# A change to a kernel

A Trainium2 kernel in raw Bass. Each change is traced through the code before it is run; then its result is given, and at the end why.

## The inputs

From the reference program:

~~~python
kernel_name = 'mk_dlrm_tower_d1_rec_r8_ca6f78'
~~~

The reference program's inputs, by name, type and shape:

~~~text
r_dense_features: float32 [2048, 128]
ids: int32 [2048, 26]
tbl_0: float32 [1000, 128]
tbl_1: float32 [12500, 128]
tbl_2: float32 [1250, 128]
tbl_3: float32 [125000, 128]
tbl_4: float32 [1250, 128]
tbl_5: float32 [1250, 128]
tbl_6: float32 [1250, 128]
tbl_7: float32 [1000, 128]
tbl_8: float32 [1000, 128]
tbl_9: float32 [12500, 128]
tbl_10: float32 [1000, 128]
tbl_11: float32 [1250, 128]
tbl_12: float32 [1250, 128]
tbl_13: float32 [1250, 128]
tbl_14: float32 [1250, 128]
tbl_15: float32 [1000, 128]
tbl_16: float32 [1250, 128]
tbl_17: float32 [12500, 128]
tbl_18: float32 [12500, 128]
tbl_19: float32 [1250, 128]
tbl_20: float32 [1250, 128]
tbl_21: float32 [1250, 128]
tbl_22: float32 [1000, 128]
tbl_23: float32 [1000, 128]
tbl_24: float32 [1250, 128]
tbl_25: float32 [1250, 128]
W_top1: float32 [607, 512]
b_top1: float32 [512]
W_top2: float32 [512, 256]
b_top2: float32 [256]
W_top3: float32 [256, 1]
~~~

## The kernel

This version passes the check below.

~~~python
from contextlib import ExitStack
import concourse.bass as bass
from concourse import mybir
F32 = mybir.dt.float32
F32R = mybir.dt.float32r
I32 = mybir.dt.int32
ALU = mybir.AluOpType
ACT = mybir.ActivationFunctionType
P = 128
D = 128
QUAD = 32
J = P // QUAD
BANK = 512
BLOCK = 4
E_RING = 10
X_SLOTS = 2
HOT_RING = 4
GATHER_GROUP = 4
HOT_TABLES = [7, 7, 7, 7]
ONE_HOT_ROWS = 1000
ALONE = 0
GROUPS = [4, 4, 4, 4]
def runs(positions):
    out = []
    for i, x in enumerate(positions):
        if out and x == out[-1][1] + out[-1][2]:
            out[-1][2] += 1
        else:
            out.append([i, x, 1])
    return out
def dlrm_kernel(nc, dense, ids, id_columns, tables, w1, b1, w2, b2, w3, out):
    B = dense.shape[0]
    TILES = B // P
    F = len(tables)
    V = F + 1
    PAIRS = V * (V - 1) // 2
    N1, N2 = w2.shape
    M1, M2 = N1 // P, N2 // P
    CH = 3
    PC = PAIRS // CH
    assert PC * CH == PAIRS and PC <= P and sum(GROUPS) == TILES and B == P * TILES
    hot = [f for f in range(F) if tables[f].shape[0] == ONE_HOT_ROWS]
    KR = 125
    KC = ONE_HOT_ROWS // KR
    NH = max(HOT_TABLES)
    BLOCKS = TILES // BLOCK
    assert len(hot) >= NH == HOT_TABLES[0] and len(HOT_TABLES) == BLOCKS
    units = [(n, i) for n in range(BLOCKS) for i in range(HOT_TABLES[n])]
    units_to = [sum(HOT_TABLES[:n]) for n in range(BLOCKS + 1)]
    UNITS = len(units)
    FIRST = units_to[1]
    members = []
    for t in range(TILES):
        arrive = [0] + [f + 1 for f in range(F) if f not in hot[:HOT_TABLES[t // BLOCK]]]
        members.append([arrive[g:g + GATHER_GROUP] for g in range(0, len(arrive), GATHER_GROUP)])
    group_at = [sum(len(m) for m in members[:t]) for t in range(TILES)]
    ring_rows = [0] * E_RING
    gathers_by = []
    for k, m in enumerate(m for tile in members for m in tile):
        ring_rows[k % E_RING] += len(m) - (0 in m)
        gathers_by.append(ring_rows[k % E_RING])
    XW = P * V
    PAD = QUAD - V
    first_pair = [g * (V - 1) - g * (g - 1) // 2 for g in range(V)]
    g_first = [sum(GROUPS[:g]) for g in range(len(GROUPS))]
    g_last = [g_first[g] + GROUPS[g] - 1 for g in range(len(GROUPS))]
    group_of = [g for g, w in enumerate(GROUPS) for _ in range(w)]
    STEPS = UNITS * KC
    def steps_before(t):
        n, k = divmod(t, BLOCK)
        here, then = units_to[min(n + 1, BLOCKS)] * KC, units_to[min(n + 2, BLOCKS)] * KC
        return here + (then - here) * k // BLOCK
    BURSTS = 4
    FILLS = [range(r, min(r + J, V - 1)) for r in range(0, V - 1, J)]
    rows_of = lambda g: [("rows", g, r) for r in FILLS]
    pairs_of = lambda g: [("pairs", g, c) for c in range(CH)]
    layer1_of = lambda g: [("layer1", g, m) for m in range(M1)]
    layer2_of = lambda g: [("layer2", g, m) for m in range(M2)]
    layer3_of = lambda g: [("layer3", g, 0)]
    after = {(t, i): [] for t in range(TILES) for i in range(BURSTS)}
    before = {t: [] for t in range(TILES + 1)}
    for g, e in enumerate(g_last):
        left = TILES - 1 - e
        if left >= 4:
            after[e + 1, 0] += rows_of(g)[:4]
            after[e + 1, 1] += rows_of(g)[4:]
            after[e + 1, 2] += pairs_of(g)[:1]
            after[e + 1, 3] += pairs_of(g)[1:]
            if left > 4:
                places = [(e + 2, 0), (e + 2, 2), (e + 3, 0), (e + 3, 2), (e + 4, 0), (e + 4, 2), (e + 5, 3)]
            else:
                places = [(e + 2, 0), (e + 2, 1), (e + 2, 2), (e + 2, 3), (e + 3, 1), (e + 3, 2), (e + 3, 3)]
            for place, part in zip(places, layer1_of(g) + layer2_of(g) + layer3_of(g)):
                after[place].append(part)
        else:
            before[e + 1] += rows_of(g) + pairs_of(g) + layer1_of(g) + layer2_of(g) + layer3_of(g)
    def mixed(picks, others):
        out = []
        for n, piece in enumerate(others):
            out += [piece] + picks[len(picks) * n // len(others):len(picks) * (n + 1) // len(others)]
        return out if others else list(picks)
    def steps_after(t, i):
        s0, s1 = steps_before(t), steps_before(t + 1)
        return min(s1, s0 - (-(s1 - s0) // BURSTS) * (i + 1))
    def between(t, i):
        picks = [("pick", t, s) for s in range(steps_after(t, i - 1), steps_after(t, i))]
        turns = [("turn", t + 1, g) for g in range(2 * i, 2 * i + 2)
                 if t + 1 < TILES - ALONE and g < len(members[t + 1])]
        return mixed(picks, mixed(after[t, i], turns))
    def at_first():
        out = []
        for s in range(steps_before(0)):
            out.append(("pick", 0, s))
            out += [("turn", 0, g) for g in range(len(members[0]))
                    if s + 1 == steps_before(0) * (4 * len(members[0]) + 6 * (g + 1)) // (10 * len(members[0]))]
        return out
    def at_start_of(t):
        return before[t] + [("turn", t, g) for g in range(len(members[t]) if TILES - ALONE <= t < TILES else 0)]
    use_at = {}
    for t in range(TILES + 1):
        for piece in before[t] + [x for i in range(BURSTS) for x in after.get((t, i), [])]:
            use_at[piece] = len(use_at)
    ctx = ExitStack()
    with ctx:
        def sb(name, shape, dt=F32):
            return ctx.enter_context(nc.sbuf_tensor(name, shape, dt))
        def sem(name):
            return ctx.enter_context(nc.semaphore(name))
        ident = sb("ident", [P, P])
        ids_sb = sb("ids_sb", [P, TILES * F], I32)
        row_of_i = sb("row_of_i", [P, KC], I32)
        row_of = sb("row_of", [P, KC])
        rows_in = sb("rows_in", [P, E_RING, GATHER_GROUP, D])
        vecs = sb("vecs", [P, X_SLOTS, XW + PAD])
        tab_hi = sb("tab_hi", [P, NH, KC, D], F32R)
        tab_lo = sb("tab_lo", [P, NH, KC, D], F32R)
        id_rows = sb("id_rows", [P, 2, BANK], I32)
        hots = sb("hots", [P, HOT_RING, BANK], F32R)
        picked = sb("picked", [P, 2, NH, BANK])
        gram = sb("gram", [P, V - 1, BLOCK, QUAD])
        pairs_row = sb("pairs_row", [P, J, PAIRS])
        pairs_col = sb("pairs_col", [P, CH, BLOCK, J, QUAD])
        dense_col = sb("dense_col", [P, 2, BLOCK, P])
        w1_dense = sb("w1_dense", [P, 2, N1])
        w1_pairs = sb("w1_pairs", [P, CH, N1])
        w2_sb = sb("w2_sb", [P, M1, N2])
        w3_sb = sb("w3_sb", [P, M2])
        b1_sb = sb("b1_sb", [P, M1])
        b2_sb = sb("b2_sb", [P, M2])
        h1 = sb("h1", [P, M1, BANK])
        h2 = sb("h2", [P, M2, BANK])
        y_sb = sb("y_sb", [P, TILES])
        flat = {"h1": h1[:, :, :].rearrange("p m n -> p (m n)"), "h2": h2[:, :, :].rearrange("p m n -> p (m n)"),
                "gram": gram[:, :, :, :].rearrange("p g k q -> p (g k q)"),
                "pairs_row": pairs_row[:, :, :].rearrange("p j n -> p (j n)")}
        rooms = [("h1", 0), ("h1", 1), ("h2", 0), ("gram", 0), ("gram", 1), ("gram", 2), ("pairs_row", 0)]
        stage = [flat[name][0:KR, n * KC * D:(n + 1) * KC * D] for name, n in rooms]
        turn_ps = ctx.enter_context(nc.psum_tensor("turn_ps", [P, BANK], F32))
        gram_ps = [ctx.enter_context(nc.psum_tensor(f"gram_ps{i}", [P, BANK], F32)) for i in range(2)]
        mlp_ps = [ctx.enter_context(nc.psum_tensor(f"mlp_ps{i}", [P, BANK], F32)) for i in range(2)]
        pick_ps = [ctx.enter_context(nc.psum_tensor(f"pick_ps{i}", [P, BANK], F32)) for i in range(2)]
        ids_ps = ctx.enter_context(nc.psum_tensor("ids_ps", [P, BANK], F32))
        ids_landed = sem("ids_landed")
        landed = [sem(f"landed{s}") for s in range(E_RING)]
        dense_landed = [sem(f"dense_landed{s}") for s in range(2)]
        table_landed = [sem(f"table_landed{i}") for i in range(NH)]
        id_rows_landed = [sem(f"id_rows_landed{s}") for s in range(2)]
        weights_landed = sem("weights_landed")
        ident_ready = sem("ident_ready")
        row_of_made = sem("row_of_made")
        row_of_ready = sem("row_of_ready")
        pads_zero = sem("pads_zero")
        w1_added = sem("w1_added")
        table_hi = sem("table_hi")
        table_lo = sem("table_lo")
        turned = sem("turned")
        turn_taken = sem("turn_taken")
        vecs_ready = sem("vecs_ready")
        ids_shown = sem("ids_shown")
        hot_made = sem("hot_made")
        hot_used = sem("hot_used")
        pick_taken = sem("pick_taken")
        gram_done = sem("gram_done")
        gram_taken = sem("gram_taken")
        bank_full = [sem(f"bank_full{i}") for i in range(2)]
        bank_taken = [sem(f"bank_taken{i}") for i in range(2)]
        y_stored = sem("y_stored")
        WEIGHT_LOADS = 2 + CH + 4
        block = ctx.enter_context(nc.Block())
        def wait_taken(eng, number):
            eng.wait_ge(bank_taken[number % 2], number // 2 + 1)
        def slot_vecs(t):
            return vecs[:, t % X_SLOTS, 0:XW].rearrange("p (s v) -> p s v", v=V)
        def unit_ids(u):
            n, i = units[u]
            return id_columns[hot[i]:hot[i] + 1, n * BANK:(n + 1) * BANK].to_broadcast([P, BANK])
        def units_shown(t):
            return min(UNITS, -(-min(STEPS, steps_before(t + 1) + HOT_RING) // KC))
        @block.sync
        def _(sp):
            sp.dma_start(ids_sb[:, :], ids.rearrange("(p t) f -> p (t f)", t=TILES)).then_inc(ids_landed, 16)
            def load_dense(t):
                k = group_at[t]
                if k >= E_RING:
                    sp.wait_ge(turned, k - E_RING + 1)
                sp.dma_start(rows_in[:, k % E_RING, 0, :],
                             dense.rearrange("(p t) d -> t p d", t=TILES)[t]).then_inc(dense_landed[t % 2], 16)
            def load_ids(u):
                if u >= 2 and u - 2 < FIRST:
                    sp.wait_ge(hot_made, KC * (u - 1))
                elif u >= 2:
                    sp.wait_ge(ids_shown, u - 2 - FIRST + 1)
                sp.dma_start(id_rows[:, u % 2, :], unit_ids(u)).then_inc(id_rows_landed[u % 2], 16)
            def load_table(i):
                sp.dma_start(stage[i], tables[hot[i]].rearrange("(p c) d -> p (c d)", c=KC)
                             ).then_inc(table_landed[i], 16)
            load_table(0)
            load_ids(0)
            load_ids(1)
            load_table(1)
            load_dense(0)
            for i in range(2, NH):
                load_table(i)
            load_dense(1)
            sp.dma_start(w1_dense[:, 0, :], w1[0:D, :]).then_inc(weights_landed, 16)
            sp.dma_start(w1_dense[:, 1, :], w1[D + PAIRS:2 * D + PAIRS, :]).then_inc(weights_landed, 16)
            for c in range(CH):
                sp.dma_start(w1_pairs[0:PC, c, :], w1[D + c * PC:D + (c + 1) * PC, :]).then_inc(weights_landed, 16)
            sp.dma_start(w2_sb[:, :, :], w2.rearrange("(k p) n -> p k n", p=P)).then_inc(weights_landed, 16)
            sp.dma_start(w3_sb[:, :], w3.rearrange("(k p) n -> p (k n)", p=P),
                         allow_slow_non_contiguous=True).then_inc(weights_landed, 16)
            sp.dma_start(b1_sb[:, :], b1.rearrange("(k p) -> p k", p=P),
                         allow_slow_non_contiguous=True).then_inc(weights_landed, 16)
            sp.dma_start(b2_sb[:, :], b2.rearrange("(k p) -> p k", p=P),
                         allow_slow_non_contiguous=True).then_inc(weights_landed, 16)
            for u in range(2, FIRST):
                load_ids(u)
            u = units_to[1]
            for t in range(TILES):
                while u < units_shown(t):
                    load_ids(u)
                    u += 1
                if t + 2 < TILES:
                    load_dense(t + 2)
            wait_taken(sp, use_at["layer3", len(GROUPS) - 1, 0])
            sp.dma_start(out.rearrange("(p t) n -> p (t n)", t=TILES), y_sb[:, :]).then_inc(y_stored, 16)
            sp.wait_ge(y_stored, 16)
        @block.gpsimd
        def _(pool):
            nc.gpsimd.memset(ident[:, :], 0.0).then_inc(row_of_made, 1)
            pool.wait_ge(row_of_made, 1)
            nc.gpsimd.affine_select(out=ident[:, :], in_=ident[:, :], compare_op=ALU.not_equal, fill=1.0, base=0,
                                    pattern=[[-1, P]], channel_multiplier=1).then_inc(ident_ready, 1)
            nc.gpsimd.iota(row_of_i[:, :], [[1, KC]], base=0, channel_multiplier=KC).then_inc(row_of_made, 1)
            pool.wait_ge(ids_landed, 16)
            for t in range(TILES):
                for g, group in enumerate(members[t]):
                    k = group_at[t] + g
                    if k >= E_RING:
                        pool.wait_ge(turned, k - E_RING + 1)
                    for i, pos in enumerate(group):
                        if pos == 0:
                            continue
                        f = pos - 1
                        nc.gpsimd.indirect_dma_start(
                            rows_in[:, k % E_RING, i, :], None, tables[f],
                            bass.IndirectOffsetOnAxis(ap=ids_sb[:, t * F + f:t * F + f + 1], axis=0),
                        ).then_inc(landed[k % E_RING], 16)
        @block.tensor
        def _(pe):
            def take_bank(number):
                if number >= 2:
                    wait_taken(pe, number - 2)
                return number % 2
            def turn(t, g):
                k = group_at[t] + g
                pe.wait_ge(landed[k % E_RING], 16 * gathers_by[k])
                if g == 0:
                    pe.wait_ge(dense_landed[t % 2], 16 * (t // 2 + 1))
                if k >= 1:
                    pe.wait_ge(turn_taken, k)
                for i in range(len(members[t][g])):
                    mm = nc.tensor.transpose(turn_ps[:, i * P:(i + 1) * P],
                                             rows_in[:, k % E_RING, i, :], ident[:, :])
                mm.then_inc(turned, 1)
            def pick(s):
                u, c = divmod(s, KC)
                i = units[u][1]
                if u < NH and c == 0:
                    pe.wait_ge(table_lo, i + 1)
                    pe.wait_ge(table_hi, i + 1)
                if c == 0 and u >= 2:
                    pe.wait_ge(pick_taken, u - 1)
                pe.wait_ge(hot_made, s + 1)
                nc.tensor.matmul(pick_ps[u % 2][:, :], tab_hi[0:KR, i, c, :], hots[0:KR, s % HOT_RING, :],
                                 start=(c == 0), stop=False)
                nc.tensor.matmul(pick_ps[u % 2][:, :], tab_lo[0:KR, i, c, :], hots[0:KR, s % HOT_RING, :],
                                 start=False, stop=(c == KC - 1)).then_inc(hot_used, 1)
            def products(t, i):
                flat = vecs[:, t % X_SLOTS, :]
                h, q0 = divmod(i * QUAD // BURSTS, QUAD // 2)
                if i == 0:
                    pe.wait_ge(vecs_ready, t + 1)
                if t >= 1 and q0 == 0:
                    pe.wait_ge(gram_taken, 2 * (t - 1) + h + 1)
                for q in range(q0, q0 + QUAD // BURSTS):
                    for j in range(J):
                        s = QUAD * j + QUAD // 2 * h + q
                        mm = nc.tensor.matmul(gram_ps[h][QUAD * j:QUAD * (j + 1), q * V:(q + 1) * V],
                                              flat[:, s * V:s * V + QUAD], flat[:, s * V:(s + 1) * V],
                                              start=True, stop=True)
                if q == QUAD // 2 - 1:
                    mm.then_inc(gram_done, 1)
            def rows(g, fill):
                w = GROUPS[g] * QUAD
                if fill[0] == 0:
                    pe.wait_ge(gram_taken, 2 * (g_last[g] + 1))
                b = take_bank(use_at["rows", g, fill])
                for i, f in enumerate(fill):
                    mm = nc.tensor.transpose(mlp_ps[b][0:w, i * P:(i + 1) * P],
                                             gram[:, f, 0:GROUPS[g], :].rearrange("p k q -> p (k q)"), ident[:, :])
                mm.then_inc(bank_full[b], 1)
            def pairs(g, c):
                w = GROUPS[g] * QUAD
                if c == 0:
                    wait_taken(pe, use_at["rows", g, FILLS[-1]])
                b = take_bank(use_at["pairs", g, c])
                for j in range(J):
                    mm = nc.tensor.transpose(mlp_ps[b][0:PC, j * w:(j + 1) * w],
                                             pairs_row[0:w, j, c * PC:(c + 1) * PC], ident[0:w, 0:w])
                mm.then_inc(bank_full[b], 1)
            def layer1(g, m):
                n = GROUPS[g] * P
                if g == 0 and m == 0:
                    pe.wait_ge(w1_added, 1)
                    pe.wait_ge(weights_landed, 16 * WEIGHT_LOADS)
                if m == 0:
                    pe.wait_ge(vecs_ready, g_last[g] + 1)
                    wait_taken(pe, use_at["pairs", g, CH - 1])
                b = take_bank(use_at["layer1", g, m])
                nc.tensor.matmul(mlp_ps[b][:, 0:n], w1_dense[:, 0, m * P:(m + 1) * P],
                                 dense_col[:, g % 2, 0:GROUPS[g], :].rearrange("p k s -> p (k s)"),
                                 start=True, stop=False)
                for c in range(CH):
                    mm = nc.tensor.matmul(
                        mlp_ps[b][:, 0:n], w1_pairs[0:PC, c, m * P:(m + 1) * P],
                        pairs_col[0:PC, c, 0:GROUPS[g], :, :].rearrange("p k j q -> p (k j q)"),
                        start=False, stop=(c == CH - 1))
                mm.then_inc(bank_full[b], 1)
            def layer2(g, m):
                n = GROUPS[g] * P
                b = take_bank(use_at["layer2", g, m])
                for k in range(M1):
                    wait_taken(pe, use_at["layer1", g, k])
                    mm = nc.tensor.matmul(mlp_ps[b][:, 0:n], w2_sb[:, k, m * P:(m + 1) * P], h1[:, k, 0:n],
                                          start=(k == 0), stop=(k == M1 - 1))
                mm.then_inc(bank_full[b], 1)
            def layer3(g, _):
                b = take_bank(use_at["layer3", g, 0])
                for m in range(M2):
                    wait_taken(pe, use_at["layer2", g, m])
                for k in range(GROUPS[g]):
                    for m in range(M2):
                        mm = nc.tensor.matmul(mlp_ps[b][:, k:k + 1], h2[:, m, k * P:(k + 1) * P], w3_sb[:, m:m + 1],
                                              start=(m == 0), stop=(m == M2 - 1))
                mm.then_inc(bank_full[b], 1)
            share = {"pick": lambda t, s: pick(s), "turn": turn, "rows": rows, "pairs": pairs, "layer1": layer1,
                     "layer2": layer2, "layer3": layer3}
            pe.wait_ge(ident_ready, 1)
            pe.wait_ge(pads_zero, X_SLOTS)
            for name, x, y in at_first():
                share[name](x, y)
            for t in range(TILES):
                for name, x, y in at_start_of(t):
                    share[name](x, y)
                for i in range(BURSTS):
                    products(t, i)
                    for name, x, y in between(t, i):
                        share[name](x, y)
            for name, x, y in at_start_of(TILES):
                share[name](x, y)
        @block.vector
        def _(dve):
            def bank_ready(number):
                dve.wait_ge(bank_full[number % 2], number // 2 + 1)
                return number % 2
            def low_half(i):
                dve.wait_ge(table_landed[i], 16)
                dve.wait_ge(table_hi, i + 1)
                nc.vector.tensor_tensor(tab_lo[0:KR, i, :, :].rearrange("p c d -> p (c d)"), stage[i],
                                        tab_hi[0:KR, i, :, :].rearrange("p c d -> p (c d)"),
                                        ALU.subtract).then_inc(table_lo, 1)
            def hot(s):
                u, c = divmod(s, KC)
                if c == 0:
                    if u < FIRST:
                        dve.wait_ge(id_rows_landed[u % 2], 16 * (u // 2 + 1))
                    else:
                        dve.wait_ge(ids_shown, u - FIRST + 1)
                if c == HOT_RING and u + 1 < NH:
                    low_half(u + 1)
                if s >= HOT_RING:
                    dve.wait_ge(hot_used, s - HOT_RING + 1)
                nc.vector.tensor_scalar(hots[0:KR, s % HOT_RING, :], (id_rows[:, u % 2, :] if u < FIRST else ids_ps[:, :])[0:KR, :], row_of[0:KR, c:c + 1], None,
                                        ALU.is_equal).then_inc(hot_made, 1)
            def take_products(t, h):
                g = group_of[t]
                k = t - g_first[g]
                dve.wait_ge(gram_done, 2 * t + h + 1)
                nc.vector.tensor_copy(
                    gram[:, :, k, QUAD // 2 * h:QUAD // 2 * (h + 1)].rearrange("p g q -> p q g"),
                    gram_ps[h][:, 0:QUAD // 2 * V].rearrange("p (q g) -> p q g", g=V)[:, :, 0:V - 1],
                ).then_inc(gram_taken, 1)
            def rows(g, fill):
                w = GROUPS[g] * QUAD
                b = bank_ready(use_at["rows", g, fill])
                for i, f in enumerate(fill):
                    src = mlp_ps[b][0:w, i * P:(i + 1) * P].rearrange("p (j v) -> p j v", j=J)
                    op = nc.vector.tensor_copy(
                        pairs_row[0:w, :, first_pair[f]:first_pair[f] + V - 1 - f], src[:, :, f + 1:V])
                op.then_inc(bank_taken[b], 1)
            def pairs(g, c):
                w = GROUPS[g]
                b = bank_ready(use_at["pairs", g, c])
                nc.vector.tensor_copy(
                    pairs_col[0:PC, c, 0:w, :, :].rearrange("p k j q -> p j k q"),
                    mlp_ps[b][0:PC, 0:J * w * QUAD].rearrange("p (j k q) -> p j k q", j=J, q=QUAD),
                ).then_inc(bank_taken[b], 1)
            def pick(t, s):
                if s + HOT_RING < STEPS:
                    hot(s + HOT_RING)
            share = {"pick": pick, "rows": rows, "pairs": pairs}
            def do_share(pieces):
                for name, x, y in pieces:
                    if name in share:
                        share[name](x, y)
            for s in range(X_SLOTS):
                nc.vector.memset(vecs[:, s, XW:XW + PAD], 0.0).then_inc(pads_zero, 1)
            dve.wait_ge(row_of_made, 2)
            nc.vector.tensor_copy(row_of[:, :], row_of_i[:, :]).then_inc(row_of_ready, 1)
            dve.wait_ge(row_of_ready, 1)
            low_half(0)
            for s in range(HOT_RING):
                hot(s)
            do_share(at_first())
            dve.wait_ge(weights_landed, 16 * WEIGHT_LOADS)
            nc.vector.tensor_tensor(w1_dense[:, 0, :], w1_dense[:, 0, :], w1_dense[:, 1, :],
                                    ALU.add).then_inc(w1_added, 1)
            for t in range(TILES):
                do_share(at_start_of(t))
                for i in range(BURSTS):
                    do_share(between(t, i))
                    if (i + 1) % (BURSTS // 2) == 0:
                        take_products(t, i // (BURSTS // 2))
            do_share(at_start_of(TILES))
        @block.scalar
        def _(act):
            def high_half(i):
                act.wait_ge(table_landed[i], 16)
                nc.scalar.copy(tab_hi[0:KR, i, :, :].rearrange("p c d -> p (c d)"), stage[i]).then_inc(table_hi, 1)
            def show_ids(u):
                act.wait_ge(id_rows_landed[u % 2], 16 * (u // 2 + 1))
                act.wait_ge(hot_made, KC * u)
                nc.scalar.copy(ids_ps[:, :], id_rows[:, u % 2, :]).then_inc(ids_shown, 1)
            def take_pick(u):
                n, i = units[u]
                act.wait_ge(hot_used, KC * (u + 1))
                if n >= 2:
                    act.wait_ge(vecs_ready, BLOCK * (n - 1))
                nc.scalar.copy(picked[:, n % 2, i, :], pick_ps[u % 2][:, :]).then_inc(pick_taken, 1)
            def pick(t, s):
                ahead = s + HOT_RING
                u, c = divmod(s, KC)
                if ahead % KC == 0 and FIRST * KC <= ahead < STEPS:
                    show_ids(ahead // KC)
                if c == KC - 1:
                    take_pick(u)
                    if u < FIRST - 1:
                        place_picked(0, range(u, u + 1))
                if c == 0 and u + 2 < NH:
                    high_half(u + 2)
            def take_turned(t, g):
                g_of, slot = group_of[t], slot_vecs(t)
                if t >= X_SLOTS and g == 0:
                    act.wait_ge(gram_done, 2 * (t - X_SLOTS + 1))
                act.wait_ge(turned, group_at[t] + g + 1)
                if g == 0:
                    nc.scalar.copy(dense_col[:, g_of % 2, t - g_first[g_of], :], turn_ps[:, 0:P])
                for i, pos, n in runs(members[t][g]):
                    op = nc.scalar.copy(slot[:, :, pos:pos + n].rearrange("p s v -> p v s"),
                                        turn_ps[:, i * P:(i + n) * P].rearrange("p (v s) -> p v s", v=n))
                op.then_inc(turn_taken, 1)
            def place_picked(t, which):
                n, k = divmod(t, BLOCK)
                if not which:
                    return
                act.wait_ge(pick_taken, units_to[n] + which[-1] + 1)
                for i, pos, m in runs([hot[i] + 1 for i in which]):
                    i += which[0]
                    op = nc.scalar.copy(slot_vecs(t)[:, :, pos:pos + m].rearrange("p s v -> p v s"),
                                        picked[:, n % 2, i:i + m, k * P:(k + 1) * P])
                if which[-1] == HOT_TABLES[n] - 1:
                    op.then_inc(vecs_ready, 1)
            def bank_ready(number):
                act.wait_ge(bank_full[number % 2], number // 2 + 1)
                return number % 2
            def layer1(g, m):
                n = GROUPS[g] * P
                if g == 0 and m == 0:
                    act.wait_ge(table_lo, NH)
                    act.wait_ge(weights_landed, 16 * WEIGHT_LOADS)
                b = bank_ready(use_at["layer1", g, m])
                nc.scalar.activation(h1[:, m, 0:n], mlp_ps[b][:, 0:n], ACT.Relu,
                                     bias=b1_sb[:, m:m + 1]).then_inc(bank_taken[b], 1)
            def layer2(g, m):
                n = GROUPS[g] * P
                b = bank_ready(use_at["layer2", g, m])
                nc.scalar.activation(h2[:, m, 0:n], mlp_ps[b][:, 0:n], ACT.Relu,
                                     bias=b2_sb[:, m:m + 1]).then_inc(bank_taken[b], 1)
            def layer3(g, _):
                b = bank_ready(use_at["layer3", g, 0])
                nc.scalar.copy(y_sb[:, g_first[g]:g_first[g] + GROUPS[g]],
                               mlp_ps[b][:, 0:GROUPS[g]]).then_inc(bank_taken[b], 1)
            share = {"pick": pick, "turn": take_turned, "layer1": layer1, "layer2": layer2, "layer3": layer3}
            def do_share(pieces):
                for name, x, y in pieces:
                    if name in share:
                        share[name](x, y)
            high_half(0)
            high_half(1)
            do_share(at_first())
            place_picked(0, range(FIRST - 1, FIRST))
            for t in range(TILES):
                do_share(at_start_of(t))
                if TILES - ALONE <= t:
                    place_picked(t, range(HOT_TABLES[-1]))
                placed = 0
                for i in range(BURSTS):
                    do_share(between(t, i))
                    if i >= BURSTS - 2 and t + 1 < TILES - ALONE:
                        n, k = divmod(t + 1, BLOCK)
                        done = HOT_TABLES[n] if k else steps_after(t, i) // KC - units_to[n]
                        place_picked(t + 1, range(placed, done))
                        placed = done
            do_share(at_start_of(TILES))
def kernel(**inputs):
    import numpy as np
    import concourse.bacc as bacc
    from concourse.bass_utils import run_bass_kernel_spmd
    nc = bacc.Bacc("TRN2", target_bir_lowering=False, num_devices=1)
    arrays = {}
    def dram_in(name, a):
        a = np.ascontiguousarray(a)
        arrays[name] = a
        return nc.dram_tensor(name, a.shape, mybir.dt.from_np(a.dtype), kind="ExternalInput").ap()
    ids = np.asarray(inputs["ids"])
    B, F = ids.shape
    tiles = B // P
    dense = dram_in("dense", inputs["r_dense_features"])
    ids_ap = dram_in("ids", ids)
    id_columns = dram_in("id_columns", ids.reshape(P, tiles, F).transpose(2, 1, 0).reshape(F, B))
    tables = [dram_in(f"tbl_{f}", inputs[f"tbl_{f}"]) for f in range(F)]
    weights = [dram_in(n, inputs[n]) for n in ("W_top1", "b_top1", "W_top2", "b_top2", "W_top3")]
    out = nc.dram_tensor("y", (B, 1), F32, kind="ExternalOutput").ap()
    dlrm_kernel(nc, dense, ids_ap, id_columns, tables, *weights, out)
    r = run_bass_kernel_spmd(nc, [arrays], core_ids=[0])
    return r.results[0]["y"]
~~~

## The check

Each version is built for the chip and then run in the instruction-level simulator with its race detector on. The run must end, and the outputs must be finite and agree with the reference within bounds. A version can fail by a data race, a semaphore race, a deadlock, NaN or inf, wrong values, a read of memory that it has not written, or a refusal by the build. The simulator fills memory that was never written with NaN and refuses most reads of bytes that still belong to an earlier tile. The race detector takes semaphore waits and drains, with what follows from them, as order. Queue order serves between TensorE's matmuls and transposes, except in the row-tile case below; on another engine it does not order a compute instruction's write after an earlier compute instruction's read, whatever the distance. It also counts as data races, when nothing orders them, two engines on one PSUM bank and 32-partition quadrant, reads included; two matmuls from different row tiles of one tiling mode into one bank and quadrant; and two Pool instructions in which different Q7 cores both read or both write the same 16 partitions, the cores being counted from each operand's start partition. A wait on an engine's compute instruction covers its earlier compute instructions. Most reads of SBUF or PSUM bytes last written under another tensor's name are refused, padding included.

## Change 1, to the kernel above

~~~diff
--- before.py
+++ after.py
@@ -19,7 +19,7 @@
 HOT_TABLES = [7, 7, 7, 7]
 ONE_HOT_ROWS = 1000
 ALONE = 0
-GROUPS = [4, 4, 4, 4]
+GROUPS = [4, 4, 4, 2, 2]
 def runs(positions):
     out = []
     for i, x in enumerate(positions):
@@ -70,7 +70,13 @@
         n, k = divmod(t, BLOCK)
         here, then = units_to[min(n + 1, BLOCKS)] * KC, units_to[min(n + 2, BLOCKS)] * KC
         return here + (then - here) * k // BLOCK
+    def mixed(picks, others):
+        out = []
+        for n, piece in enumerate(others):
+            out += [piece] + picks[-(-len(picks) * n // len(others)):-(-len(picks) * (n + 1) // len(others))]
+        return out if others else list(picks)
     BURSTS = 4
+    TURN_AFTER = [0, 1, 1, 2, 3]
     FILLS = [range(r, min(r + J, V - 1)) for r in range(0, V - 1, J)]
     rows_of = lambda g: [("rows", g, r) for r in FILLS]
     pairs_of = lambda g: [("pairs", g, c) for c in range(CH)]
@@ -79,33 +85,30 @@
     layer3_of = lambda g: [("layer3", g, 0)]
     after = {(t, i): [] for t in range(TILES) for i in range(BURSTS)}
     before = {t: [] for t in range(TILES + 1)}
-    for g, e in enumerate(g_last):
-        left = TILES - 1 - e
-        if left >= 4:
-            after[e + 1, 0] += rows_of(g)[:4]
-            after[e + 1, 1] += rows_of(g)[4:]
-            after[e + 1, 2] += pairs_of(g)[:1]
-            after[e + 1, 3] += pairs_of(g)[1:]
-            if left > 4:
-                places = [(e + 2, 0), (e + 2, 2), (e + 3, 0), (e + 3, 2), (e + 4, 0), (e + 4, 2), (e + 5, 3)]
+    late = {part: [] for part in ("layer1", "layer2", "layer3")}
+    for g, e in enumerate(g_last[:-1]):
+        after[e + 1, 0] += rows_of(g)[:4]
+        after[e + 1, 1] += rows_of(g)[4:]
+        after[e + 1, 2] += pairs_of(g)[:1]
+        after[e + 1, 3] += pairs_of(g)[1:]
+        layers = layer1_of(g) + layer2_of(g) + layer3_of(g)
+        start, end = BURSTS * (e + 2), BURSTS * (g_last[g + 1] + 1) + 2
+        for n, part in enumerate(layers):
+            t, i = divmod(start + (end - start) * n // len(layers), BURSTS)
+            if t < TILES:
+                after[t, i].append(part)
             else:
-                places = [(e + 2, 0), (e + 2, 1), (e + 2, 2), (e + 2, 3), (e + 3, 1), (e + 3, 2), (e + 3, 3)]
-            for place, part in zip(places, layer1_of(g) + layer2_of(g) + layer3_of(g)):
-                after[place].append(part)
-        else:
-            before[e + 1] += rows_of(g) + pairs_of(g) + layer1_of(g) + layer2_of(g) + layer3_of(g)
-    def mixed(picks, others):
-        out = []
-        for n, piece in enumerate(others):
-            out += [piece] + picks[len(picks) * n // len(others):len(picks) * (n + 1) // len(others)]
-        return out if others else list(picks)
+                late[part[0]].append(part)
+    g = len(GROUPS) - 1
+    before[TILES] = (mixed(late["layer1"], rows_of(g)) + mixed(late["layer2"], pairs_of(g))
+                     + mixed(late["layer3"], layer1_of(g)) + layer2_of(g) + layer3_of(g))
     def steps_after(t, i):
         s0, s1 = steps_before(t), steps_before(t + 1)
         return min(s1, s0 - (-(s1 - s0) // BURSTS) * (i + 1))
     def between(t, i):
         picks = [("pick", t, s) for s in range(steps_after(t, i - 1), steps_after(t, i))]
-        turns = [("turn", t + 1, g) for g in range(2 * i, 2 * i + 2)
-                 if t + 1 < TILES - ALONE and g < len(members[t + 1])]
+        turns = [("turn", t + 1, g) for g in range(len(members[t + 1])) if TURN_AFTER[g] == i
+                 ] if t + 1 < TILES - ALONE else []
         return mixed(picks, mixed(after[t, i], turns))
     def at_first():
         out = []
@@ -140,7 +143,7 @@
         gram = sb("gram", [P, V - 1, BLOCK, QUAD])
         pairs_row = sb("pairs_row", [P, J, PAIRS])
         pairs_col = sb("pairs_col", [P, CH, BLOCK, J, QUAD])
-        dense_col = sb("dense_col", [P, 2, BLOCK, P])
+        dense_col = sb("dense_col", [P, 3, BLOCK, P])
         w1_dense = sb("w1_dense", [P, 2, N1])
         w1_pairs = sb("w1_pairs", [P, CH, N1])
         w2_sb = sb("w2_sb", [P, M1, N2])
@@ -175,7 +178,7 @@
         table_lo = sem("table_lo")
         turned = sem("turned")
         turn_taken = sem("turn_taken")
-        vecs_ready = sem("vecs_ready")
+        picks_placed = sem("picks_placed")
         ids_shown = sem("ids_shown")
         hot_made = sem("hot_made")
         hot_used = sem("hot_used")
@@ -300,7 +303,8 @@
                 flat = vecs[:, t % X_SLOTS, :]
                 h, q0 = divmod(i * QUAD // BURSTS, QUAD // 2)
                 if i == 0:
-                    pe.wait_ge(vecs_ready, t + 1)
+                    pe.wait_ge(turn_taken, group_at[t] + len(members[t]))
+                    pe.wait_ge(picks_placed, t + 1)
                 if t >= 1 and q0 == 0:
                     pe.wait_ge(gram_taken, 2 * (t - 1) + h + 1)
                 for q in range(q0, q0 + QUAD // BURSTS):
@@ -335,11 +339,11 @@
                     pe.wait_ge(w1_added, 1)
                     pe.wait_ge(weights_landed, 16 * WEIGHT_LOADS)
                 if m == 0:
-                    pe.wait_ge(vecs_ready, g_last[g] + 1)
+                    pe.wait_ge(turn_taken, group_at[g_last[g]] + 1)
                     wait_taken(pe, use_at["pairs", g, CH - 1])
                 b = take_bank(use_at["layer1", g, m])
                 nc.tensor.matmul(mlp_ps[b][:, 0:n], w1_dense[:, 0, m * P:(m + 1) * P],
-                                 dense_col[:, g % 2, 0:GROUPS[g], :].rearrange("p k s -> p (k s)"),
+                                 dense_col[:, g % 3, 0:GROUPS[g], :].rearrange("p k s -> p (k s)"),
                                  start=True, stop=False)
                 for c in range(CH):
                     mm = nc.tensor.matmul(
@@ -466,7 +470,7 @@
                 n, i = units[u]
                 act.wait_ge(hot_used, KC * (u + 1))
                 if n >= 2:
-                    act.wait_ge(vecs_ready, BLOCK * (n - 1))
+                    act.wait_ge(picks_placed, BLOCK * (n - 1))
                 nc.scalar.copy(picked[:, n % 2, i, :], pick_ps[u % 2][:, :]).then_inc(pick_taken, 1)
             def pick(t, s):
                 ahead = s + HOT_RING
@@ -485,7 +489,7 @@
                     act.wait_ge(gram_done, 2 * (t - X_SLOTS + 1))
                 act.wait_ge(turned, group_at[t] + g + 1)
                 if g == 0:
-                    nc.scalar.copy(dense_col[:, g_of % 2, t - g_first[g_of], :], turn_ps[:, 0:P])
+                    nc.scalar.copy(dense_col[:, g_of % 3, t - g_first[g_of], :], turn_ps[:, 0:P])
                 for i, pos, n in runs(members[t][g]):
                     op = nc.scalar.copy(slot[:, :, pos:pos + n].rearrange("p s v -> p v s"),
                                         turn_ps[:, i * P:(i + n) * P].rearrange("p (v s) -> p v s", v=n))
@@ -500,7 +504,7 @@
                     op = nc.scalar.copy(slot_vecs(t)[:, :, pos:pos + m].rearrange("p s v -> p v s"),
                                         picked[:, n % 2, i:i + m, k * P:(k + 1) * P])
                 if which[-1] == HOT_TABLES[n] - 1:
-                    op.then_inc(vecs_ready, 1)
+                    op.then_inc(picks_placed, 1)
             def bank_ready(number):
                 act.wait_ge(bank_full[number % 2], number // 2 + 1)
                 return number % 2
~~~

### Trace

1. The diff, hunk by hunk.
- `GROUPS` becomes `[4, 4, 4, 2, 2]`: widths, `g_first`, `g_last`, `group_of`.
- `mixed` moves up and rounds up; `TURN_AFTER` is new.
- The `after`/`before` schedule is rebuilt, with a `late` dict; this fixes `use_at` numbers and `mlp_ps` bank order.
- `between` places turns by `TURN_AFTER`.
- `dense_col` grows from 2 to 3 slots, indexed `g % 3`.
- `vecs_ready` becomes `picks_placed`; `products` and `layer1` wait on `turn_taken`.

2. Shapes. `TILES` is 16. `rooms` uses two 1024-element pieces of `h1` and one of `h2`, and the seven old `places` fit M1 = 4, M2 = 2 plus layer3. `PC <= P` and `PAIRS` divisible by 3 admit V = 27, F = 26: PAIRS = 351, PC = 117, FILLS = 7. Then `arrive` has 1 + 19 = 20 entries, 5 groups per tile. `TURN_AFTER` has exactly 5 entries, so `TURN_AFTER[g]` stays in range; each turn is emitted once. The conditional after the comprehension keeps `members[16]` from being read.

3. Space, bytes per partition: ident 512, ids_sb 1664, row_of pair 64, rows_in 20480, vecs 27688, tables 57344, id_rows 4096, hots 8192, picked 28672, gram 13312, pairs_row 5616, pairs_col 6144, dense_col 6144, w1_dense 4096, w1_pairs 6144, w2 4096, small weights 32, h1 8192, h2 4096, y 64. The total is 206648. The Trainium skill's SBUF page gives about 208 KiB usable, 212992. About 6 KiB remains, so the extra 2048 fits.

4. Schedule by hand. `g_last` = 3, 7, 11, 13, 15.
- g=0: rows at (4,0),(4,1), pairs at (4,2),(4,3); start 20, end 34 gives layers at 20, 22, …, 32, so layer1 at (5,0),(5,2),(6,0),(6,2), layer2 at (7,0),(7,2), layer3 at (8,0).
- g=1: the same shifted, layer3 at (12,0).
- g=2: start 52, end 58 gives 52,52,53,54,55,56,57: layer1 all in tile 13, layer2 (13,3),(14,0), layer3 (14,1).
- g=3: rows and pairs in tile 14, layer1 at (15,0) twice, (15,1), (15,2), layer2 m=0 at (15,3); m=1 and layer3 are late.
- `before[16]`: 7 rows of g=4; then pairs0, layer2(3,1), pairs1, pairs2; then layer1(4,0), layer3(3), layer1(4,1..3); then layer2 and layer3 of g=4.
Every part occurs once and each group's chain is in order. The ceil slices start at 0, end at `len(picks)` and abut, so no pick is lost.

5. Do the engines agree on order and bank? `use_at` walks `before[t]` then `after[t, i]`, and `mixed` preserves that order. `take_bank(number)` waits for number − 2 before refilling, so `bank_taken` increments by VectorE and ScalarE on one semaphore are chained through the PE. That also closes the PSUM bank conflict question.

6. Is `vecs` complete at `products(t, 0)`? Turn group 4 now comes in burst 3. For k ≠ 0, `place_picked(t+1, range(0, 7))` runs after burst 2 and increments `picks_placed` before that turn. The old single wait would be too weak here, but the new `pe.wait_ge(turn_taken, group_at[t] + len(members[t]))` demands 5(t+1), the last copy's increment. Tile 0 needs 5 and 1; tile 15 needs 80 and 16. At k = 0, t+1 = 4: `steps_after(3, 2)` = 110 gives done = 6, and burst 3 gives 112, done = 7, incrementing once. Both halves are ordered.

7. Can `place_picked` overwrite a slot still being read? For tile t+1, `take_turned(t+1, 0)` remains in burst 0 and waits `gram_done` 2t, which covers tile t−1, the slot's last reader. ScalarE placements come after that wait. `picked` reuse: n = 2 waits `picks_placed` 4, n = 3 waits 8, the former counts exactly.

8. Could `dense_col` be overwritten? Group 3 takes slot 0 from tile 11 burst 0; layer1(0) ended in tile 6, and ScalarE has waited its `bank_full`. Group 4 takes slot 1 from tile 13; layer1(1) ended in tile 11 at the latest. Layer1(2), in tile 13, reads slot 2. For the read, `turn_taken` at `group_at[g_last[g]] + 1` sits on a ScalarE copy after the dense copy, and a wait covers earlier instructions. The third slot matters: two slots would put group 4 over group 2's data during tile 13.

9. `gram`: take_products(14,0) writes k=0 after burst (14,1), where VectorE has waited `bank_full` for all seven rows of group 3. Take_products(12,0) likewise follows rows of g=2. Group 4 is read only at the end, and rows waits `gram_taken` 32. `pairs_row` follows the same pattern: rows(4) follows VectorE's pairs(3) waits.

10. `pairs_col`: pairs(3) in tile 14 follow layer1(2) in tile 13; pairs(4) follow layer1(3) in tile 15. Each VectorE write waits for a PE fill issued after those matmuls. The TensorE page says matmuls complete in program order.

11. Does the interleaved tail spoil `h1` or `h2`? layer1(4,0) is written by ScalarE after its `bank_full`, behind layer2(3,1) on the PE. layer2(4,0) writes `h2` only after a PE fill behind layer3(3). layer3(3) waits both layer2(3) drains. For (13,3), layer2(2,0) writes `h2` behind layer3(1) at (12,0). Nothing unread is lost.

12. Are half-width operands legal? w = 64: rows transposes `gram[:, f, 0:2, :]`, [128,64], into [64,128]. pairs transposes [64,117] with `ident[0:64, 0:64]` into [117,64]; four pieces fill 256 columns. The partial-K transposes start at partition 0, so no second row tile shares a bank. layer1 uses n = 256 with matching `pairs_col` and `dense_col` slices, all written for k = 0, 1. layer3 fills `y_sb` columns 12:14 and 14:16, so the output is complete.

13. Deadlock? Each PE wait on a drain refers to an earlier list position, each drain to the same or an earlier fill. `show_ids`, `hot` and loads depend on pick order, which is unchanged. Gathers wait `turned` k−9; turn 4 being later delays group k+10 but forms no cycle, since that gather is needed two tiles on. `load_dense(t+2)` waits 5t+1, met in tile t−1 (tile 0's turn is in `at_first`). The simulator should find no deadlock.

14. No `vecs_ready` use is left: products, layer1, take_pick and place_picked are all converted. The riskiest new access is the read of `vecs` after a turn in burst 3, closed by the `turn_taken` wait; second is group 4's dense write, closed by `g % 3`. The forecast is a pass, the residual risk being sizes set by inputs outside the printed code.

Verdict before the run: it passes the check (chance of passing: 90 in 100).

### Result

The version passed the check.

## Why change 1 passed

A near version failed with a data race:

~~~text
RaceCondition: Single-core race (core 0)
WRITE(vecs) without proper synchronization with prior op READ(vecs) which is PE instruction #309, but this WRITE is only synchronized with PE instructions through #304.
Prior Instruction I-1574 :  PE Matmult wait:S[gram_taken]>=1 out=[dt.float32@gram_ps0_set:[[512, 32], [1, 27]]] in=[dt.float32@vecs_set+3461:[[6922, 128], [1, 27]], dt.float32@vecs_set+3461:[[6922, 128], [1, 32]]] start_tensor_calc=True stop_tensor_calc=True tile_size=(128, 32) tile_position=(0, 0) 
Current Instruction I-5794 : ACT TensorCopy wait:S[turned]>=10 out=[dt.float32@vecs_set+3482:[[6922, 128], [1, 2], [27, 128]]] in=[dt.float32@turn_ps_set:[[512, 128], [1, 256]]] 
~~~

From that version to this one:

~~~diff
--- before.py
+++ after.py
@@ -77,5 +77,5 @@
         return out if others else list(picks)
     BURSTS = 4
-    TURN_AFTER = [0, 1, 2, 2, 3]
+    TURN_AFTER = [0, 1, 1, 2, 3]
     FILLS = [range(r, min(r + J, V - 1)) for r in range(0, V - 1, J)]
     rows_of = lambda g: [("rows", g, r) for r in FILLS]
@@ -179,5 +179,5 @@
         turned = sem("turned")
         turn_taken = sem("turn_taken")
-        vecs_ready = sem("vecs_ready")
+        picks_placed = sem("picks_placed")
         ids_shown = sem("ids_shown")
         hot_made = sem("hot_made")
@@ -304,5 +304,6 @@
                 h, q0 = divmod(i * QUAD // BURSTS, QUAD // 2)
                 if i == 0:
-                    pe.wait_ge(vecs_ready, t + 1)
+                    pe.wait_ge(turn_taken, group_at[t] + len(members[t]))
+                    pe.wait_ge(picks_placed, t + 1)
                 if t >= 1 and q0 == 0:
                     pe.wait_ge(gram_taken, 2 * (t - 1) + h + 1)
@@ -339,5 +340,5 @@
                     pe.wait_ge(weights_landed, 16 * WEIGHT_LOADS)
                 if m == 0:
-                    pe.wait_ge(vecs_ready, g_last[g] + 1)
+                    pe.wait_ge(turn_taken, group_at[g_last[g]] + 1)
                     wait_taken(pe, use_at["pairs", g, CH - 1])
                 b = take_bank(use_at["layer1", g, m])
@@ -470,5 +471,5 @@
                 act.wait_ge(hot_used, KC * (u + 1))
                 if n >= 2:
-                    act.wait_ge(vecs_ready, BLOCK * (n - 1))
+                    act.wait_ge(picks_placed, BLOCK * (n - 1))
                 nc.scalar.copy(picked[:, n % 2, i, :], pick_ps[u % 2][:, :]).then_inc(pick_taken, 1)
             def pick(t, s):
@@ -504,5 +505,5 @@
                                         picked[:, n % 2, i:i + m, k * P:(k + 1) * P])
                 if which[-1] == HOT_TABLES[n] - 1:
-                    op.then_inc(vecs_ready, 1)
+                    op.then_inc(picks_placed, 1)
             def bank_ready(number):
                 act.wait_ge(bank_full[number % 2], number // 2 + 1)
~~~

The easiest place to break is `products(t, 0)`. It reads all 27 positions of each sample that it takes from tile t's `vecs` slot, while `TURN_AFTER` puts turn group 4 in burst 3. For a tile with k ≠ 0, `place_picked` gives its increment after burst 2, so that count says nothing of group 4's later copy.

The near version waited only for `vecs_ready`. Its message fits that gap. Offset 3461 is the start of slot 1, because one slot is 128·27 + 5 elements, and `wait:S[gram_taken]>=1` marks `products(1, 0)`: I-1574 belongs to tile 1. I-5794 waits for `turned` 10, which is tile 1's group 4 (5 + 4 + 1), and writes position 21 of the same slot (3482 − 3461). Nothing makes the matmul wait for that copy.

Here `pe.wait_ge(turn_taken, group_at[t] + len(members[t]))` demands 10 for tile 1, the increment on the last copy of that group; the copy in the message comes before it on ScalarE, and the wait covers it too. `pe.wait_ge(picks_placed, t + 1)` is still needed where k = 0, because the last placing follows group 4's copy. The rule comes from the message and the check: semaphore waits make order. In the kernel before the change, group 4 came in burst 2, ahead of the placing on ScalarE's queue, so the one wait covered both.

On a chip. No chip run of this version is shown, and a pass in the simulator leaves that open.

The trace in hindsight. The forecast was right. Step 6 decided it: it found that the old wait "would be too weak here" and named the `turn_taken` wait, which is the fault the near version's message shows. The recount agrees: 206648 bytes in step 3, the schedule of step 4, 110 and 112 picks giving 6 and 7 tables in step 6, and the slots of step 8. Step 2 inferred V = 27; the message's `[1, 27]` confirms it. The pass also settles, for the simulator only, the doubts over deadlock, the half-width groups and the third `dense_col` slot. The two-slot variant of step 8 was not run.

To carry over. When part of a buffer's filling is moved later on an engine's queue, check whether the reader's semaphore is still incremented after the last write; if two kinds of write can each come last, wait for both.
